# A change to a kernel

A Trainium2 kernel in Tile. Each change is traced through the code before it is run; then its result is given, and at the end why.

## The inputs

From the reference program:

~~~python
kernel_name = 'mk_xattn_ffn_d1_seqx_r2_b9cb98'
~~~

The reference program's inputs, by name, type and shape:

~~~text
x: float32 [16, 512, 512]
ctx_1024: float32 [16, 120, 512]
L0_xattn_Wq: float32 [512, 512]
L0_xattn_Wk: float32 [512, 512]
L0_xattn_Wv: float32 [512, 512]
L0_xattn_Wo: float32 [512, 512]
L0_ffn_w_gate: float32 [1536, 512]
L0_ffn_w_up: float32 [1536, 512]
L0_ffn_w_down: float32 [512, 1536]
~~~

## The kernel

This version passes the check below. Parts that the changes do not touch are left out, as marked.

~~~python
import math
from contextlib import ExitStack
import concourse.bass as bass
import concourse.tile as tile
from concourse import bass_isa, mybir
from concourse.bass import ts
from concourse._compat import with_exitstack
F32 = mybir.dt.float32
F32R = mybir.dt.float32r
I32 = mybir.dt.int32
I16 = mybir.dt.int16
U16 = mybir.dt.uint16
# ... lines 13 to 15 left out
AX = mybir.AxisListType
PSUM = bass.MemoryType.PSUM
DRAM = bass.MemoryType.DRAM
P = 128
NH = 16
DK = 32
HG = 4
LN_EPS = 1e-5
QMAX16 = 32767.0
SCALE_MIN = 1e-12
WBLOCK = 32
U16_ONE = 65536.0
SPLIT = 4096.0
# ... lines 29 to 34 stand in the diff
OVER_ALL = QMAX16 + 32.0
@with_exitstack
def tile_xattn_ffn(
    ctx: ExitStack,
    tc: tile.TileContext,
    x: bass.AP,
    cx: bass.AP,
    wq: bass.AP,
# ... lines 43 to 51 left out
    out: bass.AP,
):
    nc = tc.nc
    B, S, D = x.shape
    SK = cx.shape[1]
    FF = w_gate.shape[0]
    ND = D // P
# ... lines 59 to 65 stand in the diff
    const = ctx.enter_context(tc.tile_pool(name="const", bufs=1))
    dram = ctx.enter_context(tc.tile_pool(name="dram", bufs=1, space=DRAM))
    ident = const.tile([P, P], F32, name="ident")
    ahead = ctx.enter_context(tc.tile_pool(name="ahead", bufs=2))
    mhalf = const.tile([P, NQ], F32, name="mhalf")
# ... lines 71 to 77 stand in the diff
    x1_d = [dram.tile([NQ, P, D], F32, name=f"x1_{b}") for b in range(B)]
    g_d = dram.tile([B, P, 2, NF, S // 2], F32, name="g_d")
    B_LAST = B - 3
    u_d, p_d = (dram.tile([B - 1, P, 2, NF, S // 2], F32, name=f"{n}_d") for n in "up")
    u_last, p_last = (dram.tile([P, 2, NF, S // 2], F32, name=f"{n}_last") for n in "up")
    def row_stats(pool, t, mv, nm):
        st = pool.tile([P, 6], F32, tag="ln_st", name=f"st_{nm}", bufs=4)
        nc.vector.bn_stats(st, t)
        nc.vector.bn_aggr(mv, st)
    def inverse_std(pool, var, rstd, nm):
        ve, r0, h = (
            pool.tile([P, NQ], F32, tag=f"ln_{k}", name=f"{k}_{nm}")[:, : var.shape[1]]
            for k in ("ve", "r0", "h")
        )
        nc.gpsimd.tensor_scalar(ve, var, LN_EPS, None, ALU.add)
# ... lines 93 to 95 left out
        nc.gpsimd.tensor_scalar(h, h, -0.5, 1.5, ALU.mult, ALU.add)
        nc.gpsimd.tensor_tensor(rstd, r0, h, ALU.mult)
    class WeightBlock:
        def __init__(self, pool, bank, w, o, keep, nm):
            self.pool, self.bank, self.w, self.o, self.keep = pool, bank, w, o, keep
            self.nm, self.tag, self.I = f"{nm}_{o}", nm, w.shape[1]
        def load(self):
            self.wt = self.pool.tile(
                [P, self.I], F32, tag=f"raw_{self.tag}", name=f"wt_{self.nm}", bufs=1
            )
            nc.sync.dma_start(self.wt, self.w[ts(self.o, P), :])
        def quantize(self):
# ... lines 108 to 111 left out
            nc.vector.tensor_reduce(s, wb, AX.X, ALU.max, apply_absolute_value=True)
# ... lines 113 to 115 left out
            q = pool.tile([P, I], I16, tag=f"q_{tag}", name=f"wq_{nm}", bufs=1)
            qb = q.rearrange("p (n k) -> p n k", k=WBLOCK)
            nc.vector.tensor_tensor(
                qb, wb, r.unsqueeze(2).to_broadcast([P, nb, WBLOCK]), ALU.mult
            )
            nc.vector.tensor_scalar(q, q, 7.0, -8.0, ALU.min, ALU.max)
            nc.vector.tensor_tensor(
                wb, qb, s.unsqueeze(2).to_broadcast([P, nb, WBLOCK]), ALU.mult
            )
        def turn(self, c):
            tp = self.bank(f"tp_{self.nm}_{c}")
            for i in range(4):
                nc.tensor.transpose(tp[:, ts(i, P)], self.wt[:, ts(4 * c + i, P)], ident)
            def rest():
                hf = self.wt[:, ts(c, 512)]
                hi = hf.bitcast(I32)
                lo, mix = (
                    self.pool.tile([P, 512], F32, tag=f"rot_{k}", name=f"w{k}_{self.nm}_{c}", bufs=2)
                    for k in "ta"
                )
                nc.vector.tensor_scalar(hi, tp.bitcast(I32), HI_BITS, None, ALU.bitwise_and)
                nc.vector.tensor_tensor(lo, tp, hf, ALU.subtract)
                nc.scalar.mul(lo, lo, SPLIT)
                nc.gpsimd.tensor_tensor(mix, lo, hf, ALU.subtract)
                for k, t in enumerate((mix, lo, hf)):
                    self.keep(c, k, t)
            return rest
    with ExitStack() as at:
        p1 = at.enter_context(tc.tile_pool(name="at_1", bufs=2))
        wpool = at.enter_context(tc.tile_pool(name="at_w", bufs=1))
        p2 = at.enter_context(tc.tile_pool(name="at_2", bufs=2))
        at.enter_context(tc.manual_schedule(engines={ENG.PE, ENG.DVE, ENG.Activation}))
        ps_w = at.enter_context(tc.tile_pool(name="ps_w", bufs=3, space=PSUM))
        ps_st = at.enter_context(tc.tile_pool(name="ps_st", bufs=2, space=PSUM))
        ps_sm = at.enter_context(tc.tile_pool(name="ps_sm", bufs=1, space=PSUM))
        def load_weight(w, nm, pool):
            t = pool.tile([P, ND, D], F32, name=nm, bufs=1)
            nc.sync.dma_start(t, w.rearrange("(c p) e -> p c e", p=P))
# ... lines 154 to 165 stand in the diff
        def rotate(dst, ps, cos, sin, nm):
            n = ps.shape[1]
            v = (lambda y: y.rearrange("p (b k) -> p b k", k=SK)) if len(cos.shape) == 3 else (
                lambda y: y)
            t = p2.tile([P, S], F32, tag="rot_t", name=f"rt_{nm}")[:, :n]
            nc.vector.stream_shuffle(t, ps, pairs)
            a = p2.tile([P, S], F32, tag="rot_a", name=f"ra_{nm}")[:, :n]
            nc.vector.tensor_tensor(v(a), v(ps), cos, ALU.mult)
            nc.gpsimd.tensor_tensor(v(t), v(t), sin, ALU.mult)
            nc.gpsimd.tensor_tensor(dst, v(a), v(t), ALU.add)
        class Keys:
            def __init__(self, c):
                self.c = c
                self.cT = p1.tile([P, ND, SKC], F32, tag="cT", name=f"cT_{c}", bufs=1)
                self.vt = p1.tile([SK, BC, D], F32, tag="vt", name=f"vt_{c}")
                self.kT = p1.tile([P, NG, BC, P], F32, tag="kT", name=f"kT_{c}")
                if c == 0:
# ... lines 183 to 254 stand in the diff
                self.ao = p2.tile([P, NG, S], F32, tag="ao", name=f"ao_{self.b}")
                self.sm = ps_sm.tile([P, S], F32, tag="sm", name=f"sm_{self.b}")
                self.e = {}
            def scores(self, g, kT):
                b, qT = self.b, self.qs[g]
                self.st = [
                    ps_st.tile([P, 2, S], F32, tag="st", name=f"st_{b}_{g}_{i}") for i in range(2)
                ]
                for h in range(HG):
                    nc.tensor.matmul(
                        self.st[h // 2][:, h % 2, :], lhsT=kT[ts(h, DK), g, b % BC, :],
                        rhs=qT[ts(h, DK), :], start=True, stop=True, skip_group_check=True,
                    )
                self.mt = mts[(b * NG + g) % 2]
                for i in range(2):
                    nc.vector.tensor_reduce(
                        self.mt[:, 2 * i : 2 * i + 2, 0, :],
                        self.st[i].rearrange("p h (c j) -> p h c j", j=DK),
                        AX.X, ALU.max, apply_transpose=True,
                    )
                nc.vector.tensor_copy(self.mt[:, :, 1, :], self.mt[:, :, 0, :])
            def maxima(self, g):
                nm = f"{self.b}_{g}"
                tp = bank(f"tm_{nm}")[:, :P]
                nc.tensor.transpose(tp, self.mt.rearrange("p h k c -> p (h k c)"), ident)
                mx = p2.tile([P, DK], F32, tag="mx", name=f"mx_{nm}")
                nc.vector.tensor_reduce(
                    mx, tp.rearrange("p (a i) -> p i a", i=DK), AX.X, ALU.max
                )
                hl = p2.tile([P, DK], F32R, tag="mh", name=f"mh_{nm}")
                nc.vector.tensor_copy(hl, mx)
                lower_half(hl, mx, low_m)
                t = p2.tile([P, NB, DK], F32R, tag="nm", name=f"nm_{nm}", bufs=1)
                nc.vector.tensor_tensor(
                    t, hl.bitcast(F32).unsqueeze(1).to_broadcast([P, NB, DK]),
                    nrow.unsqueeze(2).to_broadcast([P, NB, DK]), ALU.mult,
                )
                self.nm = t.rearrange("p c i -> p (c i)")
            def exponentials(self, g):
                for h in range(HG):
                    nc.tensor.matmul(
                        self.st[h // 2][:, h % 2, :], lhsT=ones[ts(h, DK), :],
                        rhs=self.nm[ts(h, DK), :],
                        start=False, stop=True, skip_group_check=True,
                    )
                self.e[g] = []
                for i in range(2):
                    e = p2.tile([SK, 2, S], F32, tag="e", name=f"e_{self.b}_{g}_{i}", bufs=4)
                    nc.scalar.activation(e, self.st[i][:SK], AF.Exp)
                    self.e[g].append(e)
            def values(self, g, vt):
                b, e = self.b, self.e.pop(g)
                pv = bank(f"pv_{b}_{g}")
                for h in range(HG):
                    nc.tensor.matmul(
                        pv[ts(h, DK), :], lhsT=vt[:, b % BC, ts(g * HG + h, DK)],
                        rhs=e[h // 2][:, h % 2, :], start=True, stop=True,
                    )
                for h in range(HG):
                    nc.tensor.matmul(
                        self.sm[ts(h, DK), :], lhsT=sel[:SK, g, :], rhs=e[h // 2][:, h % 2, :],
                        start=(g == 0), stop=(g == NG - 1), skip_group_check=True,
                    )
                nc.scalar.copy(self.ao[:, g, :], pv)
            def reciprocals(self, part=slice(0, S)):
                if part.start == 0:
                    self.rc = p2.tile([P, S], F32, tag="rc", name=f"rc_{self.b}", bufs=1)
                    self.rh = p2.tile([P, S], F32R, tag="raw_wg", name=f"rh_{self.b}", bufs=1)
                nc.vector.reciprocal(self.rc[:, part], self.sm[:, part])
                nc.scalar.copy(self.rh[:, part], self.rc[:, part])
            def lower_reciprocals(self, part=slice(0, S)):
                lower_half(self.rh[:, part], self.rc[:, part], low_r)
            def divide(self, g, part=slice(0, S)):
                n = part.stop - part.start
                ps = bank(f"rp_{self.b}_{g}_{part.start}")[:, :n]
                nc.tensor.matmul(
                    ps, lhsT=rep[:, g, :], rhs=self.rh[:, part], start=True, stop=True
# ... lines 332 to 349 stand in the diff
            def end(self):
# ... lines 351 to 370 stand in the diff
        wk_sb = load_weight(wk, "wk_sb", p1)
        cos_q = p1.tile([P, S], F32, name="cos_q", bufs=1)
# ... lines 373 to 379 stand in the diff
            eye := bank("eye")[:, :P], lhsT=swap, rhs=swap, start=True, stop=True
        )
        nc.scalar.copy(ident, eye)
        sign = wpool.tile([P, 1], F32, name="sign")
        nc.vector.tensor_reduce(sign, swap, AX.X, ALU.add, negate=True)
        pairs = [i ^ 1 for i in range(32)]
        ones = wpool.tile([P, P], F32R, name="ones")
        nc.vector.tensor_scalar(ones, swap, 0.0, 1.0, ALU.mult, ALU.add)
        row = wpool.tile([P, DK], F32, name="row")
        nc.vector.tensor_reduce(
            row, ident.rearrange("p (h r) -> p r h", r=DK), AX.X, ALU.add
        )
        nrow = wpool.tile([P, NB], F32, name="nrow")
        nc.vector.tensor_tensor(nrow, row[:, :NB], row[:, NB:], ALU.add)
        nc.vector.tensor_scalar(nrow, nrow, -1.0, None, ALU.mult)
        low_m = wpool.tile([P, 1], F32, name="low_m")
        nc.vector.tensor_reduce(low_m, row[:, NB:], AX.X, ALU.add, negate=True)
        low_r = wpool.tile([P, 1], F32, name="low_r")
        nc.vector.tensor_reduce(
            low_r, row.rearrange("p (a k r) -> p k a r", k=2, r=NG)[:, 1], AX.XY, ALU.add,
            negate=True,
        )
        def lower_half(hl, t, low):
            nc.vector.scalar_tensor_tensor(
                out=hl, in0=hl.bitcast(F32), scalar=low, in1=t, op0=ALU.mult, op1=ALU.add
            )
        sel = wpool.tile([P, NG, DK], F32, name="sel")
        nc.vector.memset(sel, 0.0)
        for g in range(NG):
            nc.vector.memset(sel[:, g, :].rearrange("p (a k) -> p a k", k=NG)[:, :, g], 1.0)
        two_rows = wpool.tile([P, HG, NG], F32, name="two_rows")
        by_head = ident.rearrange("p (h r) -> p h r", r=DK)
        nc.vector.tensor_tensor(two_rows, by_head[:, :, :NG], by_head[:, :, NG : 2 * NG], ALU.add)
        rep = wpool.tile([P, NG, P], F32R, name="rep")
        for h in range(HG):
            for g in range(NG):
                nc.vector.tensor_copy(
                    rep[:, g, ts(h, DK)],
                    two_rows[:, h, g : g + 1].to_broadcast([P, DK]),
                )
        mts = [wpool.tile([P, HG, 2, NB], F32, name=f"mt{i}") for i in range(2)]
        cos_k = p1.tile([P, SK], F32, name="cos_k", bufs=1)
        sin_k = p1.tile([P, SK], F32, name="sin_k", bufs=1)
# ... lines 423 to 430 stand in the diff
            )
        first = [ahead.tile([P, 2, D], F32, tag="a", name=f"first_{i}") for i in range(2)]
        def first_tokens(q):
            t = first[q // 2][:, q % 2, :]
            nc.sync.dma_start(t, x1_d[0][q])
# ... lines 436 to 483 stand in the diff
                elif old:
                    old.values(NG - 1, keys[(b - 1) // BC].vt)
                here.exponentials(g)
                if weight and g == 2:
# ... lines 488 to 540 stand in the diff
        last.lower_reciprocals(halves[0])
        for g in range(NG):
            last.divide(g, halves[0])
# ... lines 544 to 565 stand in the diff
                idle, lhsT=ones, rhs=rep.rearrange("p g m -> p (g m)"), start=True, stop=True
            )
    H = S // 2
    N2 = NF // 2
    small = ctx.enter_context(tc.tile_pool(name="small", bufs=1, reuse_waits="tile"))
    ff = ctx.enter_context(tc.tile_pool(name="ff", bufs=1, reuse_waits="tile"))
    ps_tp = ctx.enter_context(tc.tile_pool(name="psf_tp", bufs=2, space=PSUM, reuse_waits="tile"))
    max_g = small.tile([P, NCH], F32, name="max_g")
    top_g = small.tile([P, NCH], F32, name="top_g")
    max_u = small.tile([P, NCH], F32, name="max_u")
    rows = small.tile([P, 2 * NCH], F32, name="rows")
    ones = small.tile([2, P], F32, name="ones")
# ... lines 578 to 588 stand in the diff
        nc.vector.tensor_reduce(m1, line[:n, :P], AX.X, ALU.max)
        m2 = small.tile([n, n], F32, name=f"diag_{nm}")
        nc.vector.tensor_scalar(m2, ident[:n, :n], m1, None, ALU.mult)
        every = bank(f"every_{nm}")
        nc.tensor.matmul(every[:, :n], lhsT=ones[:n, :], rhs=m2, start=True, stop=True)
        ma = small.tile([P, n], F32, name=f"most_{nm}")
        nc.vector.tensor_copy(ma, every[:, :n])
        return ma
    def scale_of(m, factor, nm):
        s = small.tile([P, 1], F32, name=f"scale_{nm}")
        nc.vector.tensor_scalar(s, m, factor, 1.0 / QMAX16, ALU.mult, ALU.mult)
        nc.vector.tensor_scalar(s, s, SCALE_MIN, None, ALU.max)
        r = small.tile([P, 1], F32, name=f"inv_{nm}")
        nc.vector.reciprocal(r, s)
        return s, r
    class Pieces:
        def __init__(self, pool, tag, shape, bufs, nm):
            self.mix, self.lo, self.hi = (
                pool.tile(shape, F32R, tag=f"{tag}{k}", name=f"{tag}{k}_{nm}", bufs=bufs)
                for k in ("m", "l", "h")
            )
        def all(self):
            return (self.mix, self.lo, self.hi)
    class Weights:
        def __init__(self, w_d, nm):
            self.w_d, self.nm, self.made = w_d, nm, {}
        def load(self, fs, ks=(0, 1, 2)):
            for f in fs:
                p = self.made.setdefault(f, {})
                for k in ks:
                    t = ff.tile([P, 512], F32R, tag=f"w{k}", name=f"{self.nm}_{f}_{k}", bufs=13)
                    nc.sync.dma_start(t.bitcast(F32), self.w_d[:, f, k, :])
                    p[k] = t
    def split_high(p, q, engine=nc.vector):
        engine.tensor_scalar(as_runs(p.hi, q), q, TO_256, TO_256, ALU.add, ALU.subtract)
    def split_low(p, q, mix=True):
        nc.vector.tensor_tensor(
            as_runs(p.lo, q), q, as_runs(p.hi, q).bitcast(F32), ALU.subtract
        )
        if mix:
            split_mix(p)
    def split_mix(p):
        nc.vector.scalar_tensor_tensor(
            out=p.mix, in0=p.lo.bitcast(F32), scalar=-SPLIT, in1=p.hi.bitcast(F32),
            op0=ALU.mult, op1=ALU.add,
# ... lines 634 to 636 left out
    def sums(ps, j, n, ks, lhs, rhs):
        for k in ks:
            for i in range(n):
                nc.tensor.matmul(
                    ps[:, j, :], lhsT=lhs(j, i)[k], rhs=rhs(j, i)[k],
                    start=(k == 0 and i == 0), stop=(k != 1 and i == n - 1),
                    skip_group_check=True,
# ... lines 644 to 657 left out
        for _ in range(n):
            nc.tensor.matmul(t[:, :P], lhsT=ident, rhs=ident, start=True, stop=True)
    with ExitStack() as gu:
        ps_mm = gu.enter_context(tc.tile_pool(name="psf_mm", bufs=3, space=PSUM, reuse_waits="tile"))
# ... lines 662 to 664 left out
        class Tokens:
# ... lines 666 to 672 left out
            def low(self, d, mix=True):
                split_low(self.p[d], self.q[:, :, d, :], mix)
            def keep(self):
                nc.sync.dma_start(xq_d[self.b], self.q)
            def short_mixes(self, pool, ds):
                if ds[0] == 0:
                    self.n = pool.tile([P, ND, S], I16, tag="xn", name=f"xn_{self.nm}", bufs=1)
                for d in ds:
                    nc.scalar.mul(self.n[:, d, :], self.p[d].mix.bitcast(F32), 1.0 / 256.0)
                if ds[-1] == ND - 1:
                    nc.sync.dma_start(xn_d[self.b], self.n)
            def fetch(self):
                self.room()
                nc.sync.dma_start(self.q, xq_d[self.b])
                self.n = xpool.tile([P, ND, S], I16, tag="xn", name=f"xn_{self.nm}", bufs=1)
                nc.sync.dma_start(self.n, xn_d[self.b])
            def mix(self, d):
                nc.scalar.mul(self.p[d].mix, self.n[:, d, :], 256.0)
        class Chunk:
            def __init__(self, w, x, b, f):
                self.w, self.x, self.b, self.f = w, x, b, f
                self.nm = f"{w.nm}_{b}_{f}"
            def begin(self):
                self.ps = ps_mm.tile([P, 2, S], F32, tag="mm", name=f"mm_{self.nm}")
                lhs = lambda j, d: self.w.made[2 * self.f + j][0][:, ts(d, P)]
                for d in range(ND):
                    for j in range(2):
                        nc.tensor.matmul(
                            self.ps[:, j, :], lhsT=lhs(j, d), rhs=self.x.p[d].mix,
                            start=(d == 0), stop=(d == ND - 1), skip_group_check=True,
                        )
            def divide(self):
                nc.scalar.mul(self.ps, self.ps, MIXED)
            def rest(self):
                for j in range(2):
                    sums(
                        self.ps, j, ND, (1, 2),
                        lambda j, d: {k: p[:, ts(d, P)] for k, p in self.w.made[2 * self.f + j].items()},
                        lambda j, d: self.x.p[d].all(),
                    )
            def out(self, dst):
                self.t = xpool.tile([P, 2, 2, H], F32, tag="t", name=f"t_{self.nm}", bufs=3)
                nc.scalar.copy(self.t, halves(self.ps))
                nc.sync.dma_start(part(dst, self.b, self.f), self.t)
            def largest(self, maxes, **how):
                i = self.b * N2 + self.f
                nc.vector.tensor_reduce(maxes[:, i : i + 1], self.t, AX.XYZ, ALU.max, **how)
# ... lines 720 to 724 left out
        xs = {0: Tokens(0, "g")}
        def load(b):
            xs[b] = Tokens(b, "g")
            xs[b].x1 = wp.tile([P, NQ, D], F32, tag="x1t", name=f"x1t_{b}", bufs=1)
            nc.sync.dma_start(xs[b].x1, x1_d[b].rearrange("q p d -> p q d"))
        wg.load(range(4), (0,))
# ... lines 731 to 737 stand in the diff
            nc.vector.tensor_scalar(
                xs[0].q[:, 2 * i : 2 * i + 2], t.rearrange("p q (d t) -> p q d t", t=P),
                r_x, None, ALU.mult,
            )
        def normalize(b, qs):
            for q in qs:
                nc.gpsimd.tensor_scalar(
                    xs[b].x1[:, q, :], xs[b].x1[:, q, :],
                    ln_mv[:, b, q, 0:1], ln_rstd[:, b, q : q + 1], ALU.subtract, ALU.mult,
                )
        def quantize(b):
            xi = wp.tile([P, NQ * D], I16, tag="xi", name=f"xi_{b}")
            nc.scalar.activation(
                xi, xs[b].x1.rearrange("p q d -> p (q d)"), AF.Copy, scale=r_x
# ... lines 752 to 754 left out
        def up_weight(o):
            keep = lambda c, k, t: nc.sync.dma_start(wu_d[:, o, k, :], t)
            w = WeightBlock(wp, bank, w_up, o, keep, "wu")
            rest = []
            return [
                w.load, w.quantize, lambda: rest.append(w.turn(0)), lambda: rest.pop()()
            ]
        def down_weight(o):
            keep = lambda c, k, t: nc.sync.dma_start(
                wd_d[:, 4 * c : 4 * c + 4, k, ts(o, P)], t.rearrange("p (i q) -> p i q", q=P)
            )
            w = WeightBlock(wp, bank, w_down, o, keep, "wd")
            rest = []
            def turn(c):
                if rest:
                    rest.pop()()
                if c < NF // 4:
                    rest.append(w.turn(c))
            return [w.load, w.quantize, *(lambda c=c: turn(c) for c in range(NF // 4 + 1))]
        for d in range(ND):
            xs[0].high(d, nc.vector if d < 2 else nc.gpsimd)
            xs[0].low(d)
        normalize(1, range(NQ))
        xs[0].keep()
        nc.vector.tensor_scalar(s_xw, s_x, WHOLE, None, ALU.mult)
        order = [B - 1, B - 2, *range(B - 2)]
        chunks = [Chunk(wg, b, b, f) for b in range(B) for f in range(N2)]
        chunks += [Chunk(wu, b, b, f) for b in order for f in range(N2)]
        xu = {}
        turns = []
        def tokens_of(i):
            b = chunks[i].b
            return xs[b] if i < NCH or b in order[:2] else xu[b]
        def step(i, before=None, middle=None, after=None):
            nxt = chunks[i + 1] if i + 1 < len(chunks) else None
            if nxt:
                nxt.x = tokens_of(i + 1)
                nxt.begin()
# ... lines 793 to 817 left out
        for b in range(B):
            for f in range(N2):
# ... lines 820 to 830 left out
                def after():
                    if b == 0:
                        high = {1: ((0, nc.vector), (1, nc.gpsimd), (2, nc.gpsimd)), 2: ((3, nc.vector),)}
                        low = {1: (0,), 2: (1, 2), 3: (3,)}
                    else:
                        high = {k: ((2 * k, nc.gpsimd), (2 * k + 1, nc.gpsimd)) for k in (0, 1)}
                        low = {k + 1: (k,) for k in range(ND)}
# ... lines 838 to 923 left out
        at = small.tile([P, 8], mybir.dt.uint32, name="at")
        here = small.tile([P, 1], F32, name="here")
# ... lines 926 to 946 left out
        for k in range(NCH):
# ... lines 948 to 995 left out
            if k == 2:
# ... lines 997 to 1002 left out
                low = small.tile([P, 1], F32, name="low")
# ... lines 1004 to 1020 left out
    with ExitStack() as dn:
# ... lines 1022 to 1052 left out
        class Unit:
# ... lines 1054 to 1082 left out
            def low(self, g):
# ... lines 1084 to 1097 left out
            def load(self):
                self.x1 = ahead.tile([P, 2, D], F32, tag="a", name=f"x1_{self.nm}")
                nc.sync.dma_start(
                    self.x1,
                    x1_d[self.b][2 * self.h : 2 * self.h + 2].rearrange("q p d -> p q d"),
                )
# ... lines 1104 to 1123 left out
        def unit(n):
            u = us[n]
            nxt = us[n + 1] if n + 1 < len(us) else None
# ... lines 1127 to 1189 left out
        with tc.If(nc.values_load(again[0:1, 0:1], min_val=0, max_val=1)):
            every = [(b, h, f) for b, h in units for f in range(0, NF, 4)]
            max_p = small.tile([P, len(every)], F32, name="max_p")
            for i, unit_f in enumerate(every):
                p, _ = factors(*unit_f)
# ... lines 1195 to 1238 left out
def kernel(**inputs):
# ... lines 1240 to 1248 left out
    for name, a in given.items():
        a = _np.ascontiguousarray(a)
        arrays[f"in_{name}_dram"] = a
        args.append(nc.dram_tensor(f"in_{name}_dram", a.shape, _mybir.dt.from_np(a.dtype), kind="ExternalInput").ap())
    for i, (shape, dtype) in enumerate(_OUTS):
        dt = _mybir.dt.from_np(_np.dtype(dtype))
        args.append(nc.dram_tensor(f"out_{i}_dram", shape, dt, kind="ExternalOutput").ap())
# ... lines 1256 to 1260 left out
~~~

## The check

Each version is built for the chip and then run in the instruction-level simulator with its race detector on. The run must end, and the outputs must be finite and agree with the reference within bounds. A version can fail by a data race, a semaphore race, a deadlock, NaN or inf, wrong values, a read of memory that it has not written, or a refusal by the build. The simulator fills memory that was never written with NaN and refuses most reads of bytes that still belong to an earlier tile. Tile gives a tile its slot at its first write; tiles of one tag take their slots in the order in which the code first writes them, while other ready work may be reordered; a deadlock over slots is found when the kernel is built.

## Change 1, to the kernel above

~~~diff
--- before.py
+++ after.py
@@ -29,6 +29,7 @@
 MIXED = 1.0 / (SPLIT + 1.0)
 WHOLE = (SPLIT + 1.0) / SPLIT
 HI_BITS = -4096
+LARGEST = 3.0e38
 TO_256 = 1.5 * 2.0 ** 31
 P_LEAST = 0.29
 OVER = 1.0 + 1e-5
@@ -59,7 +60,7 @@
     NF = FF // P
     NQ = S // P
     NG = NH // HG
-    BC = 4
+    BC = 2
     SKC = BC * SK
     NCH = B * (NF // 2)
     qk_scale = 1.0 / math.sqrt(DK)
@@ -71,7 +72,7 @@
     nc.vector.memset(mhalf, -0.5)
     ln_mv = const.tile([P, B, NQ, 2], F32, name="ln_mv")
     ln_rstd = const.tile([P, B, NQ], F32, name="ln_rstd")
-    max_x = const.tile([P, B * NQ], F32, name="max_x")
+    ends_x = const.tile([P, B, NQ, 2], F32, name="ends_x")
     xq_d = [dram.tile([P, NQ, ND, P], I16, name=f"xq_{b}") for b in range(B)]
     xn_d = [dram.tile([P, ND, S], I16, name=f"xn_{b}") for b in range(B)]
     wg_d, wu_d, wd_d = (dram.tile([P, NF, 3, D], F32, name=f"w{k}_d") for k in "gud")
@@ -154,12 +155,12 @@
             return t
         def bank(nm):
             return ps_w.tile([P, 512], F32, tag="w", name=nm)
-        def transposed(src, rows, dst, nm):
+        def transposed(src, rows, dst, ps):
             n = src.shape[1] // P
-            tp = bank(f"tp_{nm}").rearrange("p (n r) -> p n r", r=P)
+            tp = ps.rearrange("p (n r) -> p n r", r=P)
             for i in range(n):
                 nc.tensor.transpose(tp[:, i, :rows], src[:, ts(i, P)], ident[:rows, :rows])
-            nc.scalar.copy(dst, tp[:, :n, :rows])
+            return lambda: nc.scalar.copy(dst, tp[:, :n, :rows])
         swap = wpool.tile([P, P], F32, name="swap")
         nc.sync.dma_start(swap, rope_swap)
         NB = S // DK
@@ -183,72 +184,98 @@
                     self.ct = p1.tile([SK, BC, D], F32, tag="vt", name="ct_0")
                     for i in range(BC):
                         nc.sync.dma_start(self.ct[:, i, :], cx[i])
-                self.parts = [
-                    (f, i) for f in (self.context, self.value, self.key) for i in range(BC)
-                ]
-            def go_on(self, n):
-                for _ in range(n):
-                    if self.parts:
-                        f, i = self.parts.pop(0)
-                        f(i)
-            def context(self, i):
+                self.parts = [(f, i) for f in (self.context, self.value) for i in range(BC)]
+                self.parts += [(self.key, g) for g in range(NG)]
+            def go_on(self, ps=None):
+                f, i = self.parts.pop(0)
+                return f(i, bank("kv") if ps is None else ps)
+            def context(self, i, ps):
                 if self.c == 0:
                     ct = self.ct[:, i, :]
                 else:
-                    ct = p1.tile([SK, D], F32, tag="ct", name=f"ct_{self.c}_{i}")
+                    ct = p1.tile([SK, D], F32, tag="ct", name=f"ct_{self.c}_{i}", bufs=1)
                     nc.sync.dma_start(ct, cx[self.c * BC + i])
-                transposed(ct, SK, self.cT[:, :, ts(i, SK)], f"c_{self.c}_{i}")
-            def value(self, i):
-                ps = bank(f"vp_{self.c}_{i}")
+                return transposed(ct, SK, self.cT[:, :, ts(i, SK)], ps)
+            def value(self, i, ps):
                 for d in range(ND):
                     nc.tensor.matmul(
                         ps[:SK], lhsT=self.cT[:, d, ts(i, SK)], rhs=wv_sb[:, d, :],
                         start=(d == 0), stop=(d == ND - 1),
                     )
-                nc.scalar.copy(self.vt[:, i, :], ps[:SK])
-            def key(self, g):
-                ps = bank(f"kp_{self.c}_{g}")[:, :SKC]
+                return lambda: nc.scalar.copy(self.vt[:, i, :], ps[:SK])
+            def key(self, g, ps):
+                ps = ps[:, :SKC]
                 for d in range(ND):
                     nc.tensor.matmul(
                         ps, lhsT=wk_sb[:, d, ts(g, P)], rhs=self.cT[:, d, :],
                         start=(d == 0), stop=(d == ND - 1),
                     )
                 bc = lambda t: t.unsqueeze(1).to_broadcast([P, BC, SK])
-                rotate(self.kT[:, g, :, :SK], ps, bc(cos_k), bc(sin_k), f"k_{self.c}_{g}")
-                nc.gpsimd.tensor_copy(self.kT[:, g, :, SK:], self.kT[:, g, :, : P - SK])
+                def rest():
+                    rotate(self.kT[:, g, :, :SK], ps, bc(cos_k), bc(sin_k), f"k_{self.c}_{g}")
+                    nc.gpsimd.tensor_copy(self.kT[:, g, :, SK:], self.kT[:, g, :, : P - SK])
+                return rest
         class Element:
             def __init__(self, b):
                 self.b = b
-                self.xt = p2.tile([P, NQ, D], F32, tag="xt", name=f"xt_{b}", bufs=4)
-                nc.sync.dma_start(self.xt, x[b].rearrange("(q p) d -> p q d", p=P))
+                self.load("xt")
                 self.mv = p2.tile([P, NQ, 2], F32, tag="mv", name=f"mv_{b}")
                 self.rstd = p2.tile([P, NQ], F32, tag="rstd", name=f"rstd_{b}")
-                self.xnT = p1.tile([P, ND, S], F32, tag="xnT", name=f"xnT_{b}")
-                self.qs, self.xn = [], {}
+                self.qs, self.qp, self.xn, self.up = [], {}, {}, {}
+            def load(self, nm):
+                self.xt = p2.tile([P, NQ, D], F32, tag="xt", name=f"{nm}_{self.b}", bufs=3)
+                nc.sync.dma_start(self.xt, x[self.b].rearrange("(q p) d -> p q d", p=P))
             def stats(self, q):
                 row_stats(p2, self.xt[:, q, :], self.mv[:, q, :], f"a_{self.b}_{q}")
                 if q == NQ - 1:
                     inverse_std(p2, self.mv[:, :, 1], self.rstd, f"a_{self.b}")
             def normalize(self, q, engine=nc.gpsimd):
-                xn = p2.tile([P, D], F32, tag="xn", name=f"xn_{self.b}_{q}", bufs=3)
+                xn = p2.tile([P, D], F32, tag="xn", name=f"xn_{self.b}_{q}", bufs=4)
                 engine.tensor_scalar(
                     xn, self.xt[:, q, :], self.mv[:, q, 0:1], self.rstd[:, q : q + 1],
                     ALU.subtract, ALU.mult,
                 )
                 self.xn[q] = xn
             def turn(self, q):
-                transposed(self.xn.pop(q), P, self.xnT[:, :, ts(q, P)], f"x_{self.b}_{q}")
+                if q == 0:
+                    self.mix, self.lo, self.hi = self.pieces = [
+                        p1.tile([P, ND, S], F32R, tag=f"xn{k}", name=f"xn{k}_{self.b}", bufs=1)
+                        for k in "mlh"
+                    ]
+                full = self.xn[q].rearrange("p (d r) -> p d r", r=P)
+                transposed(self.xn[q], P, full, bank(f"tp_{self.b}_{q}"))()
+                self.up[q] = p2.tile([P, ND, P], F32, tag="xu", name=f"xu_{self.b}_{q}")
+                nc.vector.tensor_scalar(
+                    self.up[q].bitcast(I32), full.bitcast(I32), HI_BITS, None, ALU.bitwise_and
+                )
+            def halve(self, q):
+                m, l, h = (t[:, :, ts(q, P)] for t in self.pieces)
+                full = self.xn.pop(q).rearrange("p (d r) -> p d r", r=P)
+                nc.scalar.copy(h, self.up[q])
+                nc.gpsimd.tensor_tensor(l, full, h.bitcast(F32), ALU.subtract)
+            def mixed(self, q):
+                m, l, h = (t[:, :, ts(q, P)] for t in self.pieces)
+                low = self.up.pop(q)
+                nc.scalar.mul(low, l.bitcast(F32), -SPLIT)
+                nc.gpsimd.tensor_tensor(m, low, h.bitcast(F32), ALU.add)
+            def query_sums(self, g, ks):
+                for k in ks:
+                    for d in range(ND):
+                        nc.tensor.matmul(
+                            self.qp[g], lhsT=wq_pieces[k][:, d, ts(g, P)],
+                            rhs=self.pieces[k][:, d, :], start=(k == 0 and d == 0),
+                            stop=(k != 1 and d == ND - 1), skip_group_check=True,
+                        )
             def query(self, g):
-                nm = f"{self.b}_{g}"
-                ps = bank(f"qp_{nm}")
-                for d in range(ND):
-                    nc.tensor.matmul(
-                        ps, lhsT=wq_sb[:, d, ts(g, P)], rhs=self.xnT[:, d, :],
-                        start=(d == 0), stop=(d == ND - 1),
-                    )
+                self.qp[g] = bank(f"qp_{self.b}_{g}")
+                self.query_sums(g, (0,))
+                nc.scalar.mul(self.qp[g], self.qp[g], MIXED)
+            def query_rest(self, g):
+                self.query_sums(g, (1, 2))
                 def rest():
+                    nm = f"{self.b}_{g}"
                     qT = p1.tile([P, S], F32, tag="qT", name=f"qT_{nm}", bufs=5)
-                    rotate(qT, ps, cos_q, sin_q, f"q_{nm}")
+                    rotate(qT, self.qp.pop(g), cos_q, sin_q, f"q_{nm}")
                     self.qs.append(qT)
                 return rest
             def attend(self):
@@ -332,18 +359,23 @@
                 )
                 ao = self.ao[:, g, part]
                 nc.vector.tensor_tensor(ao, ps, ao, ALU.mult)
-            def output(self, q):
-                ps = bank(f"op_{self.b}_{q}")
+            def output(self, q, ps=None):
+                ps = bank(f"op_{self.b}_{q}") if ps is None else ps
                 for g in range(NG):
                     nc.tensor.matmul(
                         ps, lhsT=self.ao[:, g, ts(q, P)], rhs=wo_sb[:, g, :],
                         start=(g == 0), stop=(g == NG - 1),
                     )
-                def rest():
-                    b, x1 = self.b, self.xt[:, q, :]
-                    nc.vector.tensor_tensor(x1, ps, x1, ALU.add)
+                b, x1 = self.b, self.xt[:, q, :]
+                def add():
+                    nc.vector.tensor_tensor_reduce(
+                        out=x1, in0=ps, in1=x1, scale=1.0, scalar=-LARGEST, op0=ALU.add,
+                        op1=ALU.max, accum_out=ends_x[:, b, q, 0:1],
+                    )
+                def stats():
                     row_stats(p2, x1, ln_mv[:, b, q, :], f"f_{b}_{q}")
-                return rest
+                    nc.vector.tensor_reduce(ends_x[:, b, q, 1:2], x1, AX.X, ALU.min)
+                return add, stats
             def inverse(self, q=slice(0, NQ)):
                 b = self.b
                 inverse_std(p2, ln_mv[:, b, q, 1], ln_rstd[:, b, q], f"f_{b}_{q.start}")
@@ -351,20 +383,6 @@
                 b = self.b
                 engine = nc.scalar if b == B - 1 else nc.sync
                 engine.dma_start(x1_d[b].rearrange("q p d -> p q d"), self.xt)
-            def end_normalize(self, q, engine=nc.gpsimd):
-                b = self.b
-                xn = p2.tile([P, D], F32, tag="xn", name=f"xn1_{b}_{q}", bufs=3)
-                engine.tensor_scalar(
-                    xn, self.xt[:, q, :], ln_mv[:, b, q, 0:1], ln_rstd[:, b, q : q + 1],
-                    ALU.subtract, ALU.mult,
-                )
-                self.xn[q] = xn
-            def largest(self, q):
-                i = self.b * NQ + q
-                nc.vector.tensor_reduce(
-                    max_x[:, i : i + 1], self.xn.pop(q), AX.X, ALU.max,
-                    apply_absolute_value=True,
-                )
         keys = {0: Keys(0)}
         wv_sb = load_weight(wv, "wv_sb", p1)
         el = {0: Element(0)}
@@ -373,7 +391,8 @@
         sin_q = p1.tile([P, S], F32, name="sin_q", bufs=1)
         nc.sync.dma_start(cos_q, rope_cos)
         nc.sync.dma_start(sin_q, rope_sin)
-        wq_sb = load_weight(wq, "wq_sb", p1)
+        wq_sb, wq_up = (p2.tile([P, ND, D], F32, tag="ao", name=f"wq{i}") for i in range(2))
+        nc.sync.dma_start(wq_sb, wq.rearrange("(c p) e -> p c e", p=P))
         el[1] = Element(1)
         wo_sb = load_weight(wo, "wo_sb", wpool)
         nc.tensor.matmul(
@@ -423,8 +442,19 @@
         def tables():
             nc.vector.tensor_copy(cos_k, cos_q[:, :SK])
             nc.vector.tensor_scalar(sin_k, sin_q[:, :SK], sign, None, ALU.mult)
-            nc.vector.tensor_scalar_mul(cos_q, cos_q, qk_scale)
-            nc.vector.tensor_scalar(sin_q, sin_q, sign, qk_scale, ALU.mult, ALU.mult)
+            nc.vector.tensor_scalar_mul(cos_q, cos_q, qk_scale * WHOLE)
+            nc.vector.tensor_scalar(sin_q, sin_q, sign, qk_scale * WHOLE, ALU.mult, ALU.mult)
+        wq_pieces = [p1.tile([P, ND, D], F32R, name=f"wq_{k}", bufs=1) for k in "mlh"]
+        def query_weight(d):
+            m, l, h = (t[:, d, :] for t in wq_pieces)
+            nc.vector.tensor_scalar(
+                wq_up[:, d, :].bitcast(I32), wq_sb[:, d, :].bitcast(I32), HI_BITS, None,
+                ALU.bitwise_and,
+            )
+            nc.scalar.copy(h, wq_up[:, d, :])
+            nc.gpsimd.tensor_tensor(l, wq_sb[:, d, :], h.bitcast(F32), ALU.subtract)
+            nc.scalar.mul(l, l.bitcast(F32), SPLIT)
+            nc.gpsimd.tensor_tensor(m, l.bitcast(F32), h.bitcast(F32), ALU.subtract)
         def gate_weight(o):
             return WeightBlock(
                 p2, bank, w_gate, o, lambda c, k, t: nc.sync.dma_start(wg_d[:, o, k, :], t), "wg"
@@ -436,48 +466,90 @@
             nc.gpsimd.tensor_scalar(
                 t, t, ln_mv[:, 0, q, 0:1], ln_rstd[:, 0, q : q + 1], ALU.subtract, ALU.mult
             )
-            transposed(t, P, t.rearrange("p (d t) -> p d t", t=P), f"first_{q}")
+            transposed(t, P, t.rearrange("p (d t) -> p d t", t=P), bank(f"first_{q}"))()
+        def go_on(n):
+            for _ in range(n):
+                keys[0].go_on()()
         for q in range(NQ):
             el[0].stats(q)
-        keys[0].go_on(2 * BC)
+        go_on(2 * BC)
         tables()
         for q in range(NQ):
             el[0].normalize(q, nc.vector)
             el[0].turn(q)
+            el[0].halve(q)
+        for q in range(NQ):
+            query_weight(q)
+        for q in range(NQ):
+            el[0].mixed(q)
         for q in range(NQ):
             el[1].stats(q)
-        keys[0].go_on(BC)
+        go_on(NG)
+        el[0].query(0)
         for g in range(NG):
-            rest = el[0].query(g)
+            if g < NG - 1:
+                el[0].query(g + 1)
             el[1].normalize(g, nc.vector)
-            el[1].turn(g)
-            rest()
+            el[0].query_rest(g)()
+        for q in range(NQ):
+            el[1].turn(q)
+            if q > 0:
+                el[1].halve(q - 1)
+        for q in range(NQ - 2):
+            el[1].mixed(q)
         for b in range(B):
-            here, nxt, old, older = (el.get(b + i) for i in (0, 1, -1, -2))
+            here, nxt, old = (el.get(b + i) for i in (0, 1, -1))
             if b + 2 < B:
                 el[b + 2] = Element(b + 2)
             new = el.get(b + 2)
             weight = gate_weight(b - 1) if 1 <= b <= NF else None
-            if b % BC == 1 and b // BC + 1 < B // BC:
+            if b % BC == 0 and b // BC + 1 < B // BC:
                 keys[b // BC + 1] = Keys(b // BC + 1)
             kvs = keys.get(b // BC + 1)
+            if old:
+                old.load("xr")
+            if nxt:
+                nxt.halve(NQ - 1)
+                nxt.mixed(NQ - 2)
+                nxt.mixed(NQ - 1)
+            here.attend()
             for g in range(NG):
+                here.scores(g, keys[b // BC].kT)
+                soon, late = [], []
                 if g == 0:
-                    here.attend()
-                    if older:
-                        for q in range(3):
-                            older.end_normalize(q)
-                here.scores(g, keys[b // BC].kT)
-                rest = []
-                if g < 3:
+                    if kvs:
+                        kvs.go_on()()
+                        late.append(kvs.go_on())
+                    elif nxt:
+                        nxt.query(0)
+                        nxt.query(1)
+                        late.append(nxt.query_rest(0))
+                if g == 1:
+                    first_bank = bank("kv") if kvs else None
                     if nxt:
-                        rest.append(nxt.query((0, 2, 3)[g]))
-                elif old:
-                    rest.append(old.output(2))
+                        nxt.query(2)
+                    if kvs:
+                        soon.append(kvs.go_on(first_bank))
+                    if nxt:
+                        late.append(nxt.query_rest(2))
+                if g == 2:
+                    first_bank = bank("op") if old else None
+                    if nxt:
+                        nxt.query(3)
+                    if old:
+                        add, stats = old.output(0, first_bank)
+                        soon.append(add)
+                        late.append(stats)
+                    if nxt:
+                        late.append(nxt.query_rest(3))
+                if g == 3 and old:
+                    late += old.output(2)
+                for f in soon:
+                    f()
                 here.maxima(g)
                 if g == 1 and old:
                     old.lower_reciprocals()
-                for f in rest:
+                for f in late:
                     f()
                 if g > 0:
                     here.values(g - 1, keys[b // BC].vt)
@@ -488,53 +560,58 @@
                     weight.load()
                 if weight and g == 3:
                     weight.quantize()
-                if older and g == 0:
-                    older.largest(0)
-                    older.end_normalize(3)
-                if older and g == 2:
-                    for q in range(1, NQ):
-                        older.largest(q)
                 if new and g == 2:
                     for q in range(NQ):
                         new.stats(q)
-                    for q in range(3):
+                    for q in range(NQ):
                         new.normalize(q)
                 if b == B - 1:
                     first_tokens(g)
                 if g == 0:
+                    if nxt and kvs:
+                        nxt.query(0)
+                        nxt.query(1)
                     if old:
                         old.reciprocals()
+                    if nxt and kvs:
+                        nxt.query_rest(0)()
                     if nxt:
-                        nxt.query(1)()
+                        nxt.query_rest(1)()
                 if g == 1 and old:
                     for i in range(2):
                         old.divide(i)
-                if g < 2 and kvs:
-                    kvs.go_on(2)
+                if g == 1 and kvs:
+                    kvs.go_on()()
                 if g == 1 and old:
                     for i in range(2, NG):
                         old.divide(i)
                 if g == 2 and old:
-                    for q in range(2):
-                        old.output(q)()
+                    for f in old.output(1):
+                        f()
                 if g == 3:
                     if new:
                         new.turn(0)
-                        new.normalize(3)
                     if old:
-                        old.output(3)()
+                        for f in old.output(3):
+                            f()
                         old.end()
                         old.inverse()
                     if new:
                         new.turn(1)
+                        new.halve(0)
                     if weight:
                         rest = weight.turn(0)
                     if new:
                         new.turn(2)
+                        new.halve(1)
+                        new.mixed(0)
                         new.turn(3)
+                        new.halve(2)
+                        new.mixed(1)
                     if weight:
                         rest()
-        old, last = el[B - 2], el[B - 1]
+        last = el[B - 1]
+        last.load("xr")
         halves = [slice(i * S // 2, (i + 1) * S // 2) for i in range(2)]
         last.values(NG - 1, keys[(B - 1) // BC].vt)
         last.reciprocals(halves[0])
@@ -544,22 +621,18 @@
         last.reciprocals(halves[1])
         last.lower_reciprocals(halves[1])
         rest = last.output(0)
-        for q in range(NQ):
-            old.end_normalize(q)
-            old.largest(q)
         for g in range(NG):
             last.divide(g, halves[1])
         for q in range(NQ):
-            rest()
+            for f in rest:
+                f()
             last.inverse(slice(q, q + 1))
             if q < NQ - 1:
                 rest = last.output(q + 1)
-            if q > 0:
-                last.end_normalize(q - 1, nc.vector)
-                last.largest(q - 1)
         last.end()
-        last.end_normalize(NQ - 1, nc.vector)
-        last.largest(NQ - 1)
+        spread = lambda t: t.to_broadcast([P, B, NQ, 2])
+        nc.vector.tensor_tensor(ends_x, ends_x, spread(ln_mv[:, :, :, 0:1]), ALU.subtract)
+        nc.vector.tensor_tensor(ends_x, ends_x, spread(ln_rstd.unsqueeze(3)), ALU.mult)
         idle = bank("idle_0")
         for _ in range(18):
             nc.tensor.matmul(
@@ -578,11 +651,11 @@
     size = dict(apply_absolute_value=True)
     def bank(nm):
         return ps_tp.tile([P, 512], F32, tag="tp", name=nm)
-    def over_all(parts, nm):
+    def over_all(parts, nm, **how):
         n = len(parts)
         m = small.tile([P, n], F32, name=f"part_{nm}")
         for i, t in enumerate(parts):
-            nc.vector.tensor_reduce(m[:, i : i + 1], t, AX.X, ALU.max)
+            nc.vector.tensor_reduce(m[:, i : i + 1], t, AX.X, ALU.max, **how)
         line = bank(f"line_{nm}")
         nc.tensor.transpose(line[:n, :P], m, ident)
         m1 = small.tile([n, 1], F32, name=f"one_{nm}")
@@ -731,7 +804,7 @@
         wg.load(range(4), (1, 2))
         wg.load(range(4, 8))
         load(1)
-        s_x, r_x = scale_of(over_all([max_x], "x"), 1.0, "x")
+        s_x, r_x = scale_of(over_all([ends_x.rearrange("p b q k -> p (b q k)")], "x", **size), 1.0, "x")
         s_xw = small.tile([P, 1], F32, name="s_xw")
         xs[0].room()
         for i, t in enumerate(first):
~~~

### Trace

1. Hunks in order, no judgement.
- `LARGEST = 3.0e38`: a new constant. `BC` goes 4 to 2, so `cT`, `vt` and `kT` halve and there are twice as many `Keys`.
- `max_x` becomes `ends_x` `[P, B, NQ, 2]`.
- `transposed` takes a bank and returns the copy.
- `Keys`: parts return closures, `go_on` takes a bank, `ct` has `bufs=1`.
- `Element`: `load`, tag `xt` 4 to 3 slots, tag `xn` 4 slots, new tags `xnm`, `xnl`, `xnh` (1 slot each) and `xu`; new `halve`, `mixed`, `query_sums`, `query_rest`.
- `output` uses `tensor_tensor_reduce` into `x1` and `ends_x`; `end_normalize` and `largest` go.
- `wq_sb` and `wq_up` take tag `ao`; `wq_pieces` and `query_weight` are new; the tables are scaled by `WHOLE`.
- The prologue, the loop over `b` and the tail are reordered; `xr` reloads are added.
- `over_all` takes `**how` and is called on `ends_x` with `size`.

2. Shapes. `mt` is `[P, HG, 2, NB]` and is transposed as `"p h k c -> p (h k c)"` against a `[P, P]` bank, so 4·2·NB = 128 and NB = 16. Then S = 512 and NQ = 4. `wq.rearrange` into `[P, ND, D]` and `ts(g, P)` with NG = 4 give D = 512 and ND = 4. A bank of 512 fp32 is 2 KiB, one PSUM bank.

3. Is the split product algebraically right? For x, `m = h - S·l` with S = 4096. For wq, `l` is stored as S·l and `m = S·l - h`. The k = 0 sum gives S(lh + hl) - S²ll - hh, and it is multiplied by `MIXED` = 1/(S+1). The k = 1 and 2 sums add S·ll + hh. The total is S/(S+1) times the full product, and the tables carry `WHOLE` = (S+1)/S. The values agree.

The ScalarE scaling in PSUM falls between TensorE sums. `start=(k == 0 and d == 0)` sets the written bits over all 512 columns, and the Trainium skill's PSUM page states that ScalarE writes neither set nor clear them, so the later matmuls add. This holds.

4. Does `ends_x` give the same maximum? `accum_out=ends_x[:, b, q, 0:1]` takes the largest x1 and the `ALU.min` reduce takes the smallest. The tail subtracts the mean and multiplies by rstd for all b and q; normalization is monotone, so the larger absolute value of the two ends is the largest of the row. `in0=ps` is the only PSUM tensor input, which is legal. Every (b, q) is written by `output(0..3)` at iteration b+1, or by the tail for the last element. No fault here.

5. Tag `xt`, 3 slots. First writes run xt_0, xt_1, xt_2 (b=0), xt_3, xr_0 (b=1), xt_4, xr_1 (b=2). xt_0 and xt_1 are last read by normalizes before the loop, xt_2 at b=0, g=2. xt_3 takes xt_0's slot and xr_0 takes xt_1's. At b=2, xt_4 takes xt_2's and xr_1 takes xt_3's, whose reads end at b=1, g=2. The only other holder is xr_0, which ends with `old.end()` at b=1. No wait points forward.

6. Tag `xn`, 4 slots. `halve` pops each tile and reads it last. el[1]'s xn_1_0 needs el[0]'s xn_0_0, whose `halve(0)` comes earlier. In the loop `new.normalize` runs at g=2, after the leftover `nxt.halve(NQ-1)` at the top of the iteration. Closed.

7. Tags `xnm`, `xnl`, `xnh`, 1 slot each. The first write for b+2 is `new.halve(0)` at g=3, while `nxt.query_rest(3)` is issued at g=2. For el[1], the first `halve(0)` follows the loop containing `el[0].query_rest(3)`. These single slots are free in time.

8. Tag `xu`: how many slots, and how long is each held? The line is `self.up[q] = p2.tile([P, ND, P], F32, tag="xu", name=...)` with no `bufs`; `p2` is `tile_pool(name="at_2", bufs=2)`. So there are two slots. A tile is first written in `turn(q)` by the VectorE `tensor_scalar`, read in `halve(q)` by `nc.scalar.copy(h, self.up[q])`, then written and read in `mixed(q)`: `nc.scalar.mul(low, ...)` and the GpSimd add. Its release depends on all of those accesses, so only `mixed(q)` frees it.

9. Run the prologue for el[0]: `normalize(q)`, `turn(q)`, `halve(q)` for q = 0..3, then four `query_weight`, and only then `mixed(0..3)`.
- q=0: xu_0_0 takes slot 0. q=1: xu_0_1 takes slot 1.
- q=2: xu_0_2 needs a slot. Both are held, and the earliest release is `mixed(0)`.
- VectorE's next instruction in order is the masking write of xu_0_2; it waits on that release.
- ScalarE: after the copy of `full` for q=2 comes `nc.scalar.copy(h, self.up[2])`, which waits on that VectorE write. `mixed(0)`'s `nc.scalar.mul` stands behind it, after halves 2 and 3 and the `query_weight` copies.

So VectorE waits on ScalarE's `mixed(0)`, and ScalarE's earlier `halve(2)` waits on VectorE.

10. Can reordering free it? `tc.manual_schedule(engines={ENG.PE, ENG.DVE, ENG.Activation})` covers the whole block, and both engines of the cycle are in its set; by that line they keep code order. GpSimd, outside the set, cannot help, since its add in `mixed(0)` needs ScalarE's `mul` first. The exact meaning of `manual_schedule` is not printed; the Trainium skill does not say.

11. Does the pattern recur? el[1] does `turn(0)`, `turn(1)`, `halve(0)`, `turn(2)`, with its first `mixed` after `turn(3)`. The loop at g=3 does `turn(0)`, `turn(1)`, `halve(0)`, `turn(2)`, `halve(1)`, then `mixed(0)`: the third `xu` write again precedes the first release. The el[0] and el[1] orders want more than two slots.

12. The others, briefly. Tag `ao`: wq0 and wq1 end in `query_weight`, before ao_0 is first written. `ct` with one slot is read by transposes before the next part. In SBUF, the new pieces (+8 KiB over `xnT`, +16 KiB net for wq), `xn` (+2) and `xu` (+4) stand against savings in `xt`, `vt`, `kT`, `cT` and `ct` of about the same size; the total cannot be formed from the printed lines.

13. Weighing. Numerics, `xt`, `xn` and piece slots hold. The `xu` tag has two slots and a third first write ahead of the first release, on engines kept in code order; it is met in the prologue on every schedule that respects that order. The forecast is a deadlock over slots, found at build. The remaining doubt is an earlier refusal for space.

Verdict before the run: it deadlocks (chance of passing: 5 in 100).

### Result

The version deadlocked.

~~~text
DeadlockException: Deadlock detected!
Tile xu_0_2_308 (needed by I-309, InstTensorScalarPtr from kernel.py::248) is waiting for a slot of tag 'xu' of pool 'at_2' (bufs=2); all of that tag's slots are held by xu_0_0_284, xu_0_1_296.
Tile ct_1_1_591 (needed by I-592, InstDMACopy from kernel.py::197) is waiting for a slot of tag 'ct' of pool 'at_1' (bufs=1); all of that tag's slots are held by ct_1_0_583.
Tile xt_3_893 (needed by I-894, InstDMACopy from kernel.py::227) is waiting for a slot of tag 'xt' of pool 'at_2' (bufs=3); all of that tag's slots are held by xt_0_155, xt_1_168, xt_2_558.
If the tiles on a line above must be live at the same time, raise bufs= for their tag or give some of them another tag.
  line 1329, in kernel: with _tile.TileContext(nc) as tc:
~~~

## Why change 1 failed

Another version passed the same check. Against the failing version:

~~~diff
--- before.py
+++ after.py
@@ -476,11 +476,12 @@
         tables()
         for q in range(NQ):
             el[0].normalize(q, nc.vector)
+            if q > 1:
+                el[0].mixed(q - 2)
             el[0].turn(q)
             el[0].halve(q)
-        for q in range(NQ):
             query_weight(q)
-        for q in range(NQ):
+        for q in range(2, NQ):
             el[0].mixed(q)
         for q in range(NQ):
             el[1].stats(q)
@@ -492,11 +493,11 @@
             el[1].normalize(g, nc.vector)
             el[0].query_rest(g)()
         for q in range(NQ):
+            if q > 1:
+                el[1].mixed(q - 2)
             el[1].turn(q)
             if q > 0:
                 el[1].halve(q - 1)
-        for q in range(NQ - 2):
-            el[1].mixed(q)
         for b in range(B):
             here, nxt, old = (el.get(b + i) for i in (0, 1, -1))
             if b + 2 < B:
@@ -602,12 +603,12 @@
                     if weight:
                         rest = weight.turn(0)
                     if new:
+                        new.mixed(0)
                         new.turn(2)
                         new.halve(1)
-                        new.mixed(0)
+                        new.mixed(1)
                         new.turn(3)
                         new.halve(2)
-                        new.mixed(1)
                     if weight:
                         rest()
         last = el[B - 1]
~~~

The tag `xu` is allocated in `p2` without `bufs=`, so it has the two slots of `tile_pool(name="at_2", bufs=2)`. A tile is first written by the mask in `turn(q)` and last used in `mixed(q)`, so only `mixed(q)` releases it.

In the failing prologue, `turn(0..3)` and `halve(0..3)`, then `query_weight`, all precede `mixed(0)`. xu_0_0 and xu_0_1 take both slots, and xu_0_2 (I-309) waits for `mixed(0)`. ScalarE's `nc.scalar.mul` of `mixed(0)` stands behind its own `halve(2)` copy, which reads the tile that VectorE cannot write. That closes the cycle. The message names the tag, the holders and the waiter; that the printed `manual_schedule` line keeps VectorE and ScalarE in code order is likely, its definition not being printed.

The waits on ct_1_1 and xt_3 are likely consequences: xt_0, for one, still awaits `normalize(3)`.

The rule, from code and message: with two slots, both held, a third tile's first write must follow the last use of one of the two holders in code order where both last uses stand, on an engine kept in code order, behind an instruction that waits for that write.

The repair calls `mixed(q - 2)` before `turn(q)` in the prologue and for el[1], and `mixed(0)`, `mixed(1)` before `turn(2)`, `turn(3)` in the loop. This cures the cycle. The el[1] order had the same fault; it was not reached alone (not run).

On a chip. The build stops while the instructions are being ordered, so no program exists and nothing reaches a chip.

The trace in hindsight. The forecast was right. Step 8 decided it by finding two `xu` slots and `mixed(q)` as the only release; step 9 followed it to xu_0_2, the tile that the message names.

Step 10 rested on a guess about `manual_schedule`; the stop at xu_0_2 agrees with it. Step 11 named two further places of the same pattern, and the passing version reorders both.

The message lists xt_3 and ct_1_1, which steps 5 and 12 closed. The passing version's diff leaves those tags alone, so they were consequences. Step 13's doubt about space is settled for the passing version, which builds with the same tags; no run shows the failing one past its deadlock.

To carry over. When a change adds a tile whose life spans several methods, take the slots of its tag from its own `bufs=`, or from the pool's `bufs` if it has none, and check in code order, at every call site, that the last use of the oldest tile does not stand behind work that waits for the first write that would exceed those slots.
